# Re-timing of the statistics, projection and second-pass schedule in the pipelined cross-attention, with later query preparation in the warm-up slot

A Trainium2 kernel in raw Bass, reviewed for correctness before it was run.

## The reference

~~~python
import numpy as np
import jax
import jax.numpy as jnp
def _softmax(x, axis=-1):
    return jax.nn.softmax(x, axis=axis)
def _gelu(x):
    return jax.nn.gelu(x, approximate=True)
def _silu(x):
    return jax.nn.silu(x)
def _sigmoid(x):
    return jax.nn.sigmoid(x)
def _layernorm(x, axis=-1, eps=1e-05):
    m = jnp.mean(x, axis=axis, keepdims=True)
    v = jnp.var(x, axis=axis, keepdims=True)
    return (x - m) / jnp.sqrt(v + eps)
def _scatter_add(tgt, idx, src, axis=0):
    return tgt.at[idx].add(src)
def _segment_sum(src, seg, n):
    return jax.ops.segment_sum(src, seg, n)
kernel_name = 'mk_perceiver_d1_seqx_r4_72737c'
def setup_inputs(seed: int=0):
    np.random.seed(seed)
    _w = jnp.asarray
    def _rec_inputs():
        import jax
        import jax.numpy as jnp
        _rk = jax.random.key(seed)
        x = -0.0005207 + 1.001 * jax.random.normal(jax.random.fold_in(_rk, 1), (16, 64, 256), jnp.float32)
        _lenS = 64 - jax.random.randint(jax.random.fold_in(_rk, 7), (16,), 0, max(1, 64 // 4) + 1, jnp.int32)
        _lenS2 = 1601 - jax.random.randint(jax.random.fold_in(_rk, 8), (16,), 0, max(1, 1601 // 4) + 1, jnp.int32)
        _ctx_1024P = jax.random.normal(jax.random.fold_in(_rk, 11), (16, 16, 256), jnp.float32)
        _ctx_1024c = jax.random.dirichlet(jax.random.fold_in(_rk, 511), 0.3 * jnp.ones((16,), jnp.float32), (16, 1601))
        _ctx_1024t = jnp.einsum('bsk,bkd->bsd', _ctx_1024c, _ctx_1024P)
        _ctx_1024t = _ctx_1024t * jax.lax.rsqrt(jnp.mean(jnp.square(_ctx_1024t)) + 1e-12) * 0.953939
        ctx_1024 = -0.000514642 + 1.00011 * (_ctx_1024t + 0.3 * jax.random.normal(jax.random.fold_in(_rk, 611), (16, 1601, 256), jnp.float32))
        return (x, ctx_1024)
    x, ctx_1024 = _rec_inputs()
    def _L0_xattn_setup():
        import jax, jax.numpy as jnp
        import numpy as np
        import math
        B, S, D, H = (1, 512, 256, 16)
        DK = D // H
        DH = 64
        LOG_T_MIN = math.log(0.1)
        LOG_T_MAX = math.log(10.0)
        def _linear(x, W, b):
            return x @ W.T + b
        key = jax.random.key(seed)
        ks = jax.random.split(key, 20)
        p = 0.02
        return {'query': jax.random.normal(ks[0], (B, S, D), jnp.float32), 'key': jax.random.normal(ks[1], (B, S, D), jnp.float32), 'value': jax.random.normal(ks[2], (B, S, D), jnp.float32), 'Wq': jax.random.normal(ks[3], (D, D), jnp.float32) * p, 'bq': jax.random.normal(ks[4], (D,), jnp.float32) * p, 'Wk': jax.random.normal(ks[5], (D, D), jnp.float32) * p, 'bk': jax.random.normal(ks[6], (D,), jnp.float32) * p, 'Wv': jax.random.normal(ks[7], (D, D), jnp.float32) * p, 'bv': jax.random.normal(ks[8], (D,), jnp.float32) * p, 'Wo': jax.random.normal(ks[9], (D, D), jnp.float32) * p, 'bo': jax.random.normal(ks[10], (D,), jnp.float32) * p, 'w1': jax.random.normal(ks[11], (DH, 3), jnp.float32) * 0.3, 'b1': jax.random.normal(ks[12], (DH,), jnp.float32) * 0.1, 'w2': jax.random.normal(ks[13], (DH, DH), jnp.float32) * 0.1, 'b2': jax.random.normal(ks[14], (DH,), jnp.float32) * 0.1, 'w3': jax.random.normal(ks[15], (1, DH), jnp.float32) * 0.1, 'b3': jnp.full((1,), (LOG_T_MIN + LOG_T_MAX) / 2, jnp.float32)}
    _L0_xattn_all = _L0_xattn_setup()
    _L0_xattn_in = {k: v for k, v in _L0_xattn_all.items() if k in ('Wq', 'bq', 'Wk', 'bk', 'Wv', 'bv', 'Wo', 'bo', 'w1', 'b1', 'w2', 'b2', 'w3', 'b3')}
    del _L0_xattn_all
    def _L0_attn_setup():
        import jax, jax.numpy as jnp
        import numpy as np
        B, S, DIM, SDIM = (4, 1024, 256, 64)
        key = jax.random.key(seed)
        ks = jax.random.split(key, 10)
        def lin(k, din, dout):
            return jax.random.normal(k, (din, dout), jnp.float32) / np.float32(np.sqrt(din))
        return {'x': jax.random.normal(ks[0], (B, S, DIM), jnp.float32), 'ln_g': jnp.ones((DIM,), jnp.float32), 'ln_b': jnp.zeros((DIM,), jnp.float32), 'mix_w': jax.random.normal(ks[1], (DIM, 1, 3), jnp.float32) * 0.3, 'mix_b': jnp.zeros((DIM,), jnp.float32), 'Wi': lin(ks[2], DIM, DIM), 'bi': jnp.zeros((DIM,), jnp.float32), 'Wsin': lin(ks[3], DIM, SDIM), 'bsin': jnp.zeros((SDIM,), jnp.float32), 'Wd': lin(ks[4], DIM, SDIM), 'bd': jnp.zeros((SDIM,), jnp.float32), 'Wsel': lin(ks[5], DIM, SDIM), 'bsel': jnp.zeros((SDIM,), jnp.float32), 'Wso': lin(ks[6], SDIM, DIM), 'bso': jnp.zeros((DIM,), jnp.float32), 'Wg': lin(ks[7], DIM, DIM), 'bg': jnp.zeros((DIM,), jnp.float32), 'Wout': lin(ks[8], DIM, DIM), 'bout': jnp.zeros((DIM,), jnp.float32)}
    _L0_attn_all = _L0_attn_setup()
    _L0_attn_in = {k: v for k, v in _L0_attn_all.items() if k in ('ln_g', 'ln_b', 'mix_w', 'mix_b', 'Wi', 'bi', 'Wsin', 'bsin', 'Wd', 'bd', 'Wsel', 'bsel', 'Wso', 'bso', 'Wg', 'bg', 'Wout', 'bout')}
    del _L0_attn_all
    def _L0_ffn_setup():
        import jax, jax.numpy as jnp
        import numpy as np
        BLOCK = 16
        _GRID = jnp.array([0.0, 0.5, 1.0, 1.5, 2.0, 3.0, 4.0, 6.0], dtype=jnp.float32)
        _MID = jnp.array([0.25, 0.75, 1.25, 1.75, 2.5, 3.5, 5.0], dtype=jnp.float32)
        def fp4_quant_dequant(x):
            shape = x.shape
            xb = x.reshape(shape[:-1] + (shape[-1] // BLOCK, BLOCK))
            scale = jnp.max(jnp.abs(xb), axis=-1, keepdims=True) / 6.0
            scale = jnp.maximum(scale, jnp.float32(1e-12))
            xn = xb / scale
            idx = jnp.searchsorted(_MID, jnp.abs(xn))
            q = _GRID[idx] * jnp.sign(xn) * scale
            return q.reshape(shape)
        def fp4_linear(x, w):
            xq = fp4_quant_dequant(x)
            wq = fp4_quant_dequant(w)
            return jnp.einsum('bsk,nk->bsn', xq, wq)
        key = jax.random.key(seed)
        k1, k2, k3, k4 = jax.random.split(key, 4)
        H, I = (256, 704)
        x = jax.random.normal(k1, (4, 1024, H), dtype=jnp.float32)
        w_gate = jax.random.normal(k2, (I, H), dtype=jnp.float32) * 0.02
        w_up = jax.random.normal(k3, (I, H), dtype=jnp.float32) * 0.02
        w_down = jax.random.normal(k4, (H, I), dtype=jnp.float32) * 0.02
        return {'x': x, 'w_gate': w_gate, 'w_up': w_up, 'w_down': w_down}
    _L0_ffn_all = _L0_ffn_setup()
    _L0_ffn_in = {k: v for k, v in _L0_ffn_all.items() if k in ('w_gate', 'w_up', 'w_down')}
    del _L0_ffn_all
    return {'x': x, 'ctx_1024': ctx_1024, 'L0_xattn_Wq': _L0_xattn_in['Wq'], 'L0_xattn_bq': _L0_xattn_in['bq'], 'L0_xattn_Wk': _L0_xattn_in['Wk'], 'L0_xattn_bk': _L0_xattn_in['bk'], 'L0_xattn_Wv': _L0_xattn_in['Wv'], 'L0_xattn_bv': _L0_xattn_in['bv'], 'L0_xattn_Wo': _L0_xattn_in['Wo'], 'L0_xattn_bo': _L0_xattn_in['bo'], 'L0_xattn_w1': _L0_xattn_in['w1'], 'L0_xattn_b1': _L0_xattn_in['b1'], 'L0_xattn_w2': _L0_xattn_in['w2'], 'L0_xattn_b2': _L0_xattn_in['b2'], 'L0_xattn_w3': _L0_xattn_in['w3'], 'L0_xattn_b3': _L0_xattn_in['b3'], 'L0_attn_ln_g': _L0_attn_in['ln_g'], 'L0_attn_ln_b': _L0_attn_in['ln_b'], 'L0_attn_mix_w': _L0_attn_in['mix_w'], 'L0_attn_mix_b': _L0_attn_in['mix_b'], 'L0_attn_Wi': _L0_attn_in['Wi'], 'L0_attn_bi': _L0_attn_in['bi'], 'L0_attn_Wsin': _L0_attn_in['Wsin'], 'L0_attn_bsin': _L0_attn_in['bsin'], 'L0_attn_Wd': _L0_attn_in['Wd'], 'L0_attn_bd': _L0_attn_in['bd'], 'L0_attn_Wsel': _L0_attn_in['Wsel'], 'L0_attn_bsel': _L0_attn_in['bsel'], 'L0_attn_Wso': _L0_attn_in['Wso'], 'L0_attn_bso': _L0_attn_in['bso'], 'L0_attn_Wg': _L0_attn_in['Wg'], 'L0_attn_bg': _L0_attn_in['bg'], 'L0_attn_Wout': _L0_attn_in['Wout'], 'L0_attn_bout': _L0_attn_in['bout'], 'L0_ffn_w_gate': _L0_ffn_in['w_gate'], 'L0_ffn_w_up': _L0_ffn_in['w_up'], 'L0_ffn_w_down': _L0_ffn_in['w_down']}
def reference(x, ctx_1024, L0_xattn_Wq, L0_xattn_bq, L0_xattn_Wk, L0_xattn_bk, L0_xattn_Wv, L0_xattn_bv, L0_xattn_Wo, L0_xattn_bo, L0_xattn_w1, L0_xattn_b1, L0_xattn_w2, L0_xattn_b2, L0_xattn_w3, L0_xattn_b3, L0_attn_ln_g, L0_attn_ln_b, L0_attn_mix_w, L0_attn_mix_b, L0_attn_Wi, L0_attn_bi, L0_attn_Wsin, L0_attn_bsin, L0_attn_Wd, L0_attn_bd, L0_attn_Wsel, L0_attn_bsel, L0_attn_Wso, L0_attn_bso, L0_attn_Wg, L0_attn_bg, L0_attn_Wout, L0_attn_bout, L0_ffn_w_gate, L0_ffn_w_up, L0_ffn_w_down):
    import jax
    import jax.numpy as jnp
    def _L0_xattn_ref(query, key, value, Wq, bq, Wk, bk, Wv, bv, Wo, bo, w1, b1, w2, b2, w3, b3):
        import jax, jax.numpy as jnp
        import numpy as np
        import math
        B, S, D, H = (1, 512, 256, 16)
        DK = D // H
        DH = 64
        LOG_T_MIN = math.log(0.1)
        LOG_T_MAX = math.log(10.0)
        def _linear(x, W, b):
            return x @ W.T + b
        b, sq, d = query.shape
        sk = key.shape[1]
        h, dk = (H, DK)
        Q = _linear(query, Wq, bq).reshape(b, sq, h, dk).transpose(0, 2, 1, 3)
        K = _linear(key, Wk, bk).reshape(b, sk, h, dk).transpose(0, 2, 1, 3)
        V = _linear(value, Wv, bv).reshape(b, sk, h, dk).transpose(0, 2, 1, 3)
        qk = jnp.einsum('bhqd,bhkd->bhqk', Q, K)
        scores = qk / math.sqrt(dk)
        mean_sim = scores.mean(axis=(-2, -1))
        max_sim = scores.max(axis=-1).mean(axis=-1)
        probs = jax.nn.softmax(scores, axis=-1)
        entropy_proxy = jnp.var(probs, axis=-1, ddof=1).mean(axis=-1)
        feats = jnp.stack([mean_sim, max_sim, entropy_proxy], axis=-1)
        hidden = jax.nn.gelu(_linear(feats, w1, b1), approximate=False)
        hidden = jax.nn.gelu(_linear(hidden, w2, b2), approximate=False)
        log_t = jnp.clip(_linear(hidden, w3, b3), LOG_T_MIN, LOG_T_MAX)
        t = jnp.exp(log_t)[..., None]
        attn_scores = qk / (2.0 * t)
        attn = jax.nn.softmax(attn_scores, axis=-1)
        attn = jnp.nan_to_num(attn, nan=0.0)
        out = jnp.einsum('bhqk,bhkd->bhqd', attn, V)
        out = out.transpose(0, 2, 1, 3).reshape(b, sq, d)
        return _linear(out, Wo, bo)
    def _L0_attn_ref(x, ln_g, ln_b, mix_w, mix_b, Wi, bi, Wsin, bsin, Wd, bd, Wsel, bsel, Wso, bso, Wg, bg, Wout, bout):
        import jax, jax.numpy as jnp
        import numpy as np
        B, S, DIM, SDIM = (4, 1024, 256, 64)
        eps = 1e-05
        mu = jnp.mean(x, axis=-1, keepdims=True)
        var = jnp.mean(jnp.square(x - mu), axis=-1, keepdims=True)
        h = (x - mu) * jax.lax.rsqrt(var + eps) * ln_g + ln_b
        hc = jnp.transpose(h, (0, 2, 1))
        mixed = jax.lax.conv_general_dilated(hc, mix_w, window_strides=(1,), padding=[(1, 1)], dimension_numbers=('NCH', 'OIH', 'NCH'), feature_group_count=hc.shape[1])
        mixed = jnp.transpose(mixed + mix_b[None, :, None], (0, 2, 1))
        u = jnp.tanh(mixed @ Wi + bi)
        x_state = jnp.tanh(mixed @ Wsin + bsin)
        decay = jax.nn.sigmoid(mixed @ Wd + bd)
        select = jax.nn.sigmoid(mixed @ Wsel + bsel)
        def step(state, inp):
            dt, xt = inp
            state = dt * state + (1.0 - dt) * xt
            return (state, state)
        init = jnp.zeros((x.shape[0], x_state.shape[-1]), x.dtype)
        _, states = jax.lax.scan(step, init, (jnp.swapaxes(decay, 0, 1), jnp.swapaxes(x_state, 0, 1)))
        states = jnp.swapaxes(states, 0, 1)
        y = select * states @ Wso + bso
        g = jax.nn.sigmoid(mixed @ Wg + bg)
        out = (g * y + (1.0 - g) * u) @ Wout + bout
        return x + out
    def _L0_ffn_ref(x, w_gate, w_up, w_down):
        import jax, jax.numpy as jnp
        import numpy as np
        BLOCK = 16
        _GRID = jnp.array([0.0, 0.5, 1.0, 1.5, 2.0, 3.0, 4.0, 6.0], dtype=jnp.float32)
        _MID = jnp.array([0.25, 0.75, 1.25, 1.75, 2.5, 3.5, 5.0], dtype=jnp.float32)
        def fp4_quant_dequant(x):
            shape = x.shape
            xb = x.reshape(shape[:-1] + (shape[-1] // BLOCK, BLOCK))
            scale = jnp.max(jnp.abs(xb), axis=-1, keepdims=True) / 6.0
            scale = jnp.maximum(scale, jnp.float32(1e-12))
            xn = xb / scale
            idx = jnp.searchsorted(_MID, jnp.abs(xn))
            q = _GRID[idx] * jnp.sign(xn) * scale
            return q.reshape(shape)
        def fp4_linear(x, w):
            xq = fp4_quant_dequant(x)
            wq = fp4_quant_dequant(w)
            return jnp.einsum('bsk,nk->bsn', xq, wq)
        gate = fp4_linear(x, w_gate)
        y = fp4_linear(x, w_up)
        h = jax.nn.silu(gate) * y
        return fp4_linear(h, w_down)
    x = x + _L0_xattn_ref(_layernorm(x, axis=-1), ctx_1024, ctx_1024, L0_xattn_Wq, L0_xattn_bq, L0_xattn_Wk, L0_xattn_bk, L0_xattn_Wv, L0_xattn_bv, L0_xattn_Wo, L0_xattn_bo, L0_xattn_w1, L0_xattn_b1, L0_xattn_w2, L0_xattn_b2, L0_xattn_w3, L0_xattn_b3)
    x = x + _L0_attn_ref(_layernorm(x, axis=-1), L0_attn_ln_g, L0_attn_ln_b, L0_attn_mix_w, L0_attn_mix_b, L0_attn_Wi, L0_attn_bi, L0_attn_Wsin, L0_attn_bsin, L0_attn_Wd, L0_attn_bd, L0_attn_Wsel, L0_attn_bsel, L0_attn_Wso, L0_attn_bso, L0_attn_Wg, L0_attn_bg, L0_attn_Wout, L0_attn_bout)
    x = x + _L0_ffn_ref(_layernorm(x, axis=-1), L0_ffn_w_gate, L0_ffn_w_up, L0_ffn_w_down)
    return x
_drawn_inputs = setup_inputs
def setup_inputs(seed=0):
    import zlib
    import numpy as np
    out = dict(_drawn_inputs(seed))
    spreads = {'L0_attn_ln_g': (1.0, 0.588),
     'L0_attn_ln_b': (0.0, 0.549),
     'L0_attn_mix_b': (0.0, 0.374),
     'L0_attn_bi': (0.0, 0.435),
     'L0_attn_bsin': (0.0, 0.8),
     'L0_attn_bd': (0.0, 0.8),
     'L0_attn_bsel': (0.0, 0.8),
     'L0_attn_bso': (0.0, 0.308),
     'L0_attn_bg': (0.0, 0.8),
     'L0_attn_bout': (0.0, 0.1)}
    factors = {'L0_xattn_Wq': 8.0,
     'L0_xattn_bq': 8.0,
     'L0_xattn_Wk': 8.0,
     'L0_xattn_bk': 8.0,
     'L0_xattn_bv': 8.0,
     'L0_xattn_bo': 2.713,
     'L0_xattn_w1': 8.0,
     'L0_xattn_b1': 8.0,
     'L0_xattn_w2': 8.0,
     'L0_xattn_b2': 8.0,
     'L0_xattn_w3': 8.0,
     'L0_attn_Wd': 5.172,
     'L0_attn_Wsel': 5.677,
     'L0_ffn_w_gate': 3.433,
     'L0_ffn_w_up': 3.032,
     'L0_ffn_w_down': 2.986}
    for name, (base, spread) in spreads.items():
        noise = np.random.default_rng([zlib.crc32(name.encode()), seed]).standard_normal(out[name].shape)
        drawn = base * np.exp(spread * noise) if base else spread * noise
        out[name] = jnp.asarray(drawn.astype(out[name].dtype))
    for name, factor in factors.items():
        out[name] = (out[name] * factor).astype(out[name].dtype)
    return out
~~~

## The kernel before

This version passed the check below.

Parts that the change does not touch are left out, as marked.

~~~python
from contextlib import ExitStack
import concourse.bass as bass
from concourse import mybir
ALU = mybir.AluOpType
ACT = mybir.ActivationFunctionType
AX = mybir.AxisListType
F32 = mybir.dt.float32
F32R = mybir.dt.float32r
I32 = mybir.dt.int32
P = 128
B = 16
SQ = 64
D = 256
DB = D // P
NTOK = B * SQ
TILES = NTOK // P
H = 16
HD = D // H
SK = 1601
NPAIR = H // 2
PPB = NPAIR // DB
QT4 = H // 4
TW = 4 * SQ
CH = [(0, 400), (400, 400), (800, 400), (1200, 401)]
NCH = len(CH)
CW = max(w for _, w in CH)
KTILES = (SK + P - 1) // P
KLAST = SK - (KTILES - 1) * P
GW = H // DB * SQ
S1U = NCH * NPAIR
S2U = KTILES * DB
VU = (KTILES + 1) // 2
DH = 64
SD = 64
FF = 704
FT = (FF + P - 1) // P
FLAST = FF - (FT - 1) * P
FC = FF // 2
QB = 16
EPS = 1e-5
NPR = 3
NKF = 3
LOG_T_MAX = 2.302585092994046
LOG_T_MIN = -LOG_T_MAX
STEPS = S1U
SQ_ACT = [u for u in range(S1U) if u % 4 == 3 or 1 <= u < 12]
SQ_DVE = [u for u in range(S1U) if u not in SQ_ACT]
HALF = P // 2
def key_ring(n):
    n -= NCH
    return n % NKF, NCH + (n - NKF if n >= NKF else (6, 7, 5)[n] - 2 * NCH)
def before(u):
    return (u - 3, 0) if u >= 3 else ((S1U - 3, S1U - 2, S1U - 1)[(u + 1) % 3], 1)
PJ_PLAN = [(1, ("v", 3, 0)), (4, ("m", 0)), (5.5, ("m", 1)), (6, ("m", 2)), (7, ("k", 2, 0, 0)), (9, ("k", 2, 1, 0)),
           (10, ("v", 4, 0)), (12, ("k", 3, 0, 0)), (14, ("k", 3, 1, 0)), (15, ("v", 5, 0)), (16, ("v", 6, 0)),
           (18, ("v", 0, 1)), (20, ("k", 0, 0, 1)), (22, ("k", 0, 1, 1)), (24, ("v", 1, 1)), (27, ("k", 1, 0, 1)),
           (29, ("k", 1, 1, 1)), (31, ("v", 2, 1))]
N_M = sum(w[0] == "m" for _, w in PJ_PLAN)
N_OLD = sum(w[0] != "m" and w[-1] == 0 for _, w in PJ_PLAN)
N_NEW = len(PJ_PLAN) - N_M - N_OLD
CTX_FIRST = {("v", 0, 1): 0, ("v", 1, 1): 1, ("v", 3, 0): 2, ("v", 4, 0): 3}
CTX_LAST = [("v", 1, 1), ("v", 3, 0), ("v", 4, 0), ("v", 6, 0)]
Q_AT = 12
MASK_AT = [13, 15]
S2_AT = [12 + v * 26 // (S2U - 1) for v in range(S2U)]
STATS_AT = [1, 3, 7, 8, 9]
W_AT, C_AT, GELU_AT = 2, 8, 5
DEN_AT = 9
FIN_AT = [10, 11]
Q2_AT = [9, 10]
COL = {}
for _n, _w in [("bq", 2), ("bk", 2), ("bv", 2), ("b1", 1), ("b2", 1), ("b3", 1), ("ln_g", 2), ("ln_b", 2),
               ("mix_w", 6), ("mix_b", 2), ("bi", 2), ("bsin", 1), ("bd", 1), ("bsel", 1), ("bso", 2), ("bg", 2)]:
    COL[_n] = sum(w for _, w in COL.values()), _w
NCOL = sum(w for _, w in COL.values())
CST = {"half": (0, 2), "par": (2, 2), "head": (4, QT4 * H)}
NCST = 4 + QT4 * H
QN = 10
WQ_CALLS = 6
WT_USES = 9
TL_USES = 15
NCONST, NLATE = 12, 8
SC_DIFF, SC_VAR, SC_CLIP, SC_Q2S, SC_N = 2, 11, 12, 17, 20
KS_N = 5
FIN_PV, FIN_N = 4, 7
SETUP_HALVES = 6
SETUP_MV = SETUP_LN = SETUP_HALVES + 2 * TILES
WQ_SLOT = {0: {2: 0, 8: 1, 14: 2, 20: 3}, 1: {10: 4, 16: 5}}
W_SLOT = {1: {8: 0, 11: 1, 14: 2, 17: 3, 20: 4, 23: 5}, 2: {8: 6, 11: 7, 14: 8}}
T_AT = {"wo": 12, "h_t": 18, "state": 21, "u": 23, "g": 25, "y": 27, "out": 29, "x_t": 36, "gate0": 38, "up0": 41,
        "gate1": 43, "up1": 46, "h_t0": 54, "h_t1": 56, "down": 58}
LN_AT = [14, 16, 31]
QUANT_AT = {LN_AT[2] + 1: (0, range(0, 5)), LN_AT[2] + 2: (0, range(5, 10)),
            **{T_AT["up1"] + 2 + i: (1, range(2 * i, 2 * i + 2)) for i in range(5)}}
TD_STEPS = ["x1a", "x1", "bn2", "ag2", "xin", "bn3", "base", "ag3", "h0", "c1g0", "c1g1", "c2g0", "c2g1", "c3g0",
            "c3g1", "dec", "dec2", "drive", "selh", "zero", "scan", "ss", "gg", "y0", "y1", "zm", "zt", "x2a", "x2",
            "bn4", "ag4", "xn4", "gate0", "up0", "gate1", "up1", "outs"]
TD = {n: i for i, n in enumerate(TD_STEPS)}
TD_N = len(TD_STEPS)
TA_STEPS = ["ht0", "ht1", "xst", "dec", "sel", "u0", "u1", "g0", "g1", "xq", "th0", "th1", "hq0", "hq1"]
TA = {n: i for i, n in enumerate(TA_STEPS)}
TA_N = len(TA_STEPS)
class Slot:
    def __init__(self, it, r, b=None):
        self.it, self.r, self.b = it, r, b
        self.first = 1 if b is None else 0
        self.par = r % 2
        self.tail = b is None or b >= 3
    def lin(self, k, c=0):
        return self.it * (2 * k) + (2 * k * self.first + k * self.r + c)
    def tile(self, k, c=0):
        return self.it * k + (c - k + k * self.first)
    def prev(self):
        if self.b is None:
            return Slot(self.it, self.r - 1)
        return Slot((self.b - 2) // 2, 1 + (self.b - 2) % 2, self.b - 1)
    def unit(self, step, lag):
        return (self, step - lag) if step >= lag else (self.prev(), STEPS + step - lag)
    def second(self, step, lag):
        at, s = (step - lag, self)
        if at < S2_AT[0]:
            at, s = STEPS + at, self.prev()
        return s, (S2_AT.index(at) if at in S2_AT else S2U)
    def td(self, name):
        return self.tile(TD_N, 1 if name is None else TD[name] + 2)
    def ta(self, name):
        return self.tile(TA_N, TA[name] + 1)
    def tl(self, use):
        return self.tile(TL_USES, use + 1)
    def qc(self, call):
        return self.tile(2 * QN, QN * (WQ_CALLS + call + 1))
    def q32(self, off):
        return self.it * 32 + 32 * ((self.r + off) // 2 + 1 + self.first)
    def has(self, lo, hi):
        return self.b is None or lo <= self.b <= hi
    def pj(self, n):
        if self.b is None:
            return self.lin(N_M + N_OLD + N_NEW, N_NEW + N_OLD + N_NEW - (N_M + N_OLD + N_NEW) + n)
        full = N_M + N_OLD + N_NEW
        if self.b == -1:
            return n
        if self.b == 0:
            return N_NEW + n
        if self.b <= B - 1:
            return N_NEW + N_OLD + N_NEW + full * (self.b - 1) + n
        return N_NEW + N_OLD + N_NEW + full * (B - 2) + N_M + N_OLD + n
    def after(self, what):
        return next(use + 1 for _, use, w in self.plan() if w == what)
    def plan(self):
        got = []
        for step, what in PJ_PLAN:
            if what[0] == "m":
                ok = self.has(1, B)
            elif what[-1] == 0:
                ok = self.has(0, B - 1)
            else:
                ok = self.has(-1, B - 2)
            if ok:
                got.append((step, self.pj(len(got)), what))
        return got
def need(eng, sem, value):
    if isinstance(value, int) and value <= 0:
        return
    eng.wait_ge(sem, value)
def run(eng, slot):
    for b in (-1, 0, 1, 2):
        slot(Slot((b - 1) // 2, 1 + (b - 1) % 2, b))
    with eng.Fori(0, B // 2 - 2) as it:
        slot(Slot(it, 1))
        slot(Slot(it, 2))
    for b in range(B - 1, B + 3):
        slot(Slot((b - 1) // 2, 1 + (b - 1) % 2, b))
def build(nc, t, q_dram, out):
    ctx = ExitStack()
    with ctx:
        def sb(name, shape, dt=F32):
            return ctx.enter_context(nc.sbuf_tensor(name, shape, dt))
        def ps(name):
            return ctx.enter_context(nc.psum_tensor(name, [P, 512], F32))
        def sem(name):
            return ctx.enter_context(nc.semaphore(name))
# ... lines 182 to 240 left out
        taken = [0]
        def part(n):
            taken[0] += n
            return late[:, taken[0] - n:taken[0]]
        xt, x1, xin, h0, x2 = (part(D) for _ in range(5))
        xn4, outs = xin, h0
        mixt, ut, gt, zt, xqt = (part(DB * P).rearrange("p (a b) -> p a b", b=P) for _ in range(5))
        rows = part(2 * D).rearrange("p (a b) -> p a b", b=D)
        th = part(FC)
        hb = part(FF)
        qa = sb("qa", [P, 3 * D])
        hqt = qa[:, :].rearrange("p (a b) -> p a b", b=P)
# ... lines 253 to 273 left out
        s1_full, s1_max, s1_exp, s1_sq = (sem(n) for n in ("s1_full", "s1_max", "s1_exp", "s1_sq"))
        qbd_ready = sem("qbd_ready")
        pj_full, pj_free = sem("pj_full"), sem("pj_free")
        ks_ready = sem("ks_ready")
# ... lines 278 to 296 left out
        def _(sp):
# ... lines 298 to 323 left out
            def slot(s):
                if s.tail and s.r == 1:
                    need(sp, wt_out, WT_USES)
                    need(sp, td, s.td(None))
                    sp.dma_start(xt[:, :], t["x"][span(s.tile(P), P), :]).then_inc(xt_in, 16)
                if s.has(0, B - 2):
                    for c, (lo, w) in enumerate(CH):
                        if c == NCH - 1:
                            if s.has(1, B):
                                need(sp, sc, s.lin(SC_N, SC_Q2S - SC_N))
                            load_queries(1 - s.par, s.lin(SQ, SQ))
# ... lines 335 to 341 left out
                if s.tail and s.r == 2:
                    need(sp, td, s.td("outs"))
                    sp.dma_start(out[span(s.tile(P), P), :], outs[:, :]).then_inc(out_done, 16)
# ... lines 345 to 347 left out
        def _(pe):
# ... lines 349 to 364 left out
            pe.wait_ge(setup_act, 8)
            def project(s, use, what):
                need(pe, pj_free, use)
                if what in CTX_FIRST:
# ... lines 369 to 396 left out
            def scores(s, u):
# ... lines 398 to 400 left out
                if u == 0:
                    need(pe, qbd_ready, s.lin(2, 2))
                if p in (0, NPAIR // DB):
                    n = 2 * c + (p > 0)
# ... lines 405 to 411 left out
                w += c == NCH - 1
                for part in range(2):
                    mm = nc.tensor.matmul(s1p[u % 3][:, 0:w], qbd[s.par][:, part, t4, P * j:P * j + P],
                                          kst[s.par][:, t4, lo:lo + w], start=(part == 0), stop=(part == 1))
                mm.then_inc(s1_full, 1)
            def scores2(s, v):
                k, g = v // DB, v % DB
                m = P if k < KTILES - 1 else KLAST
                if v == 0:
                    need(pe, q2_ready, s.lin(1, 0))
                    need(pe, q2_pool, s.lin(2, 0))
                need(pe, s2_exp, s.lin(S2U, v - 1 - S2U))
                nc.tensor.matmul(s2p[v % 2][0:m, :], ones_r[:, 0:m],
                                 shift[:, PPB * g:PPB * g + PPB, :].rearrange("p a b -> p (a b)"),
                                 start=True, stop=False, skip_group_check=True)
                for i in range(2):
                    t4 = 2 * g + i
                    for part in range(2):
                        mm = nc.tensor.matmul(s2p[v % 2][0:m, TW * i:TW * i + TW],
                                              kst[1 - s.par][:, t4, P * k:P * k + m], q2bd[:, part, t4, :],
                                              start=False, stop=(part == 1), skip_group_check=True)
                mm.then_inc(s2_full, 1)
            def probs(g, k):
                return acc[:, g, :] if k == 0 else pring[:, (DB * k + g - DB) % NPR, :]
            def values(s, v):
                k, g = v // DB, v % DB
                m = P if k < KTILES - 1 else KLAST
                if v == 0:
                    need(pe, fin_c, s.lin(FIN_N, FIN_PV - 2 * FIN_N))
                need(pe, s2_exp, s.lin(S2U, v + 1 - S2U))
                for j in range(PPB):
                    p = PPB * g + j
                    mm = nc.tensor.matmul(pvp[32 * j:32 * j + 32, P * g:P * g + P],
                                          vt[1 - s.par][0:m, k, 32 * p:32 * p + 32],
                                          probs(g, k)[0:m, P * j:P * j + P], start=(k == 0 and g == 0),
                                          stop=(k == KTILES - 1), skip_group_check=True)
                mm.then_inc(pv_done, 1)
            def denominators(s):
                need(pe, p_added, s.lin(S2U - DB, -(S2U - DB)))
                for j in range(PPB):
                    for g in range(DB):
# ... lines 453 to 558 left out
            def slot(s):
                plan = {step: (use, what) for step, use, what in s.plan()}
                for step in range(STEPS):
                    if step - 0.5 in plan:
                        project(s, *plan[step - 0.5])
                    if s.has(0, B - 1):
                        scores(s, step)
                    s_, v = s.second(step, 0)
                    if s_.has(1, B) and v < S2U:
                        scores2(s_, v)
                    s_, v = s.second(step, 2)
                    if s_.has(1, B) and v < S2U:
                        values(s_, v)
                    if step == DEN_AT and s.has(2, B + 1):
                        denominators(s)
                    if step in plan:
                        project(s, *plan[step])
                    if s.b in W_SLOT and step in W_SLOT[s.b]:
                        weights(W_SLOT[s.b][step])
                    if s.tail:
# ... lines 579 to 581 left out
        def _(act):
# ... lines 583 to 589 left out
            for k in range(4):
                g, half = k % 2, k // 2
                act.wait_ge(setup_pe, 4 + k + 1)
                nc.scalar.activation(qt[:, g, 512 * half:512 * half + 512], banks[k][:, :], ACT.Identity,
                                     bias=halves[:, 4 + g:5 + g], scale=0.25).then_inc(setup_act, 1)
            def project(s, use, what):
                if what[0] == "v" or what == ("m", 2):
                    return
# ... lines 598 to 604 left out
                lo, w = CH[c]
                if c == 0 and g == 0:
                    need(act, ks_ready, s.lin(KS_N, KS_N))
                n = 2 * NCH * off + 2 * c + g
# ... lines 609 to 613 left out
            def exp1(s, u):
# ... lines 615 to 618 left out
                if was in SQ_DVE:
                    need(act, s1_sq, s.lin(len(SQ_DVE), SQ_DVE.index(was) + 1 - len(SQ_DVE) * back))
                else:
                    need(act, s1_sqa, s.lin(len(SQ_ACT), SQ_ACT.index(was) + 1 - len(SQ_ACT) * back))
                nc.scalar.activation(ering[:, u % 3, 0:w], s1p[u % 3][:, 0:w], ACT.Exp,
                                     bias=negm[s.par][:, p, c:c + 1],
# ... lines 625 to 630 left out
            def exp2(s, v):
                k, g = v // DB, v % DB
                m = P if k < KTILES - 1 else KLAST
                need(act, s2_full, s.lin(S2U, v + 1 - S2U))
                if k == 0:
                    need(act, den_done, s.lin(1, -1))
                    dst = acc[:, g, :]
                else:
                    need(act, p_added, s.lin(S2U - DB, v - DB - NPR + 1 - (S2U - DB)))
                    need(act, pv_done, s.lin(S2U, (v - NPR if v - NPR >= DB else v - NPR - DB) + 1 - S2U))
                    dst = pring[0:m, (v - DB) % NPR, :]
                nc.scalar.activation(dst, s2p[v % 2][0:m, :], ACT.Exp).then_inc(s2_exp, 1)
# ... lines 643 to 664 left out
                                             tlp[:, P * g:P * g + P].rearrange("p (b n) -> p b n", b=2), ACT.Identity,
                                             bias=col("ln_b", g), scale=col("ln_g", g)).then_inc(ta, 1)
                elif pos == T_AT["state"] + 1:
                    need(act, tl_full, s.tl(2))
                    for k, (b, sc_) in enumerate(((col("bsin", 0, SD), 1.0), (halves[0:SD, 0:1], 0.5),
                                                  (halves[0:SD, 1:2], 0.5))):
                        nc.scalar.activation(sdt[:, k, :], tlp[0:SD, P * k:P * k + P], ACT.Tanh, bias=b,
                                             scale=sc_).then_inc(ta, 1)
                elif pos == T_AT["u"] + 1:
                    need(act, tl_full, s.tl(3))
                    for g in range(DB):
                        nc.scalar.activation(ut[:, g, :], tlp[:, P * g:P * g + P], ACT.Tanh,
                                             bias=col("bi", g)).then_inc(ta, 1)
                elif pos == T_AT["g"] + 1:
                    need(act, tl_full, s.tl(4))
                    for g in range(DB):
                        nc.scalar.activation(gt[:, g, :], tlp[:, P * g:P * g + P], ACT.Tanh,
                                             bias=halves[:, 2 + g:3 + g], scale=0.5).then_inc(ta, 1)
                elif pos == T_AT["x_t"] + 1:
                    need(act, tl_full, s.tl(7))
                    nc.scalar.activation(xqt[:, :, :].rearrange("p a b -> p (a b)"), tlp[:, 0:D],
                                         ACT.Identity).then_inc(ta, 1)
                elif pos in (T_AT["gate0"] + 1, T_AT["gate1"] + 1):
                    c = 0 if pos == T_AT["gate0"] + 1 else 1
                    need(act, tl_full, s.tl(8 + 2 * c))
                    nc.scalar.activation(th[:, :], tlp[:, 0:FC], ACT.Tanh, scale=0.5).then_inc(ta, 1)
                elif pos == T_AT["h_t0"] + 1:
                    need(act, tl_full, s.tl(12))
                    nc.scalar.activation(hqt[:, 0:4, :].rearrange("p a b -> p (a b)"), tlp[:, :],
                                         ACT.Identity).then_inc(ta, 1)
                elif pos == T_AT["h_t1"] + 1:
                    need(act, tl_full, s.tl(13))
                    nc.scalar.activation(hqt[:, 4, :], tlp[:, 0:P], ACT.Identity)
                    nc.scalar.activation(hqt[0:FLAST, 5, :], tlp[0:FLAST, P:2 * P], ACT.Identity).then_inc(ta, 1)
            def slot(s):
                plan = {step: (use, what) for step, use, what in s.plan()}
                for step in range(STEPS):
                    if s.has(1, B) and step == W_AT:
                        need(act, sc, s.lin(SC_N, SC_DIFF - SC_N))
                        nc.scalar.activation(st[:, 1, :, :], st[:, 0, :, :], ACT.Exp).then_inc(w_ready, 1)
                    if s.has(1, B) and step == GELU_AT + 1:
                        project(s, *plan[GELU_AT + 0.5])
                    if s.has(1, B) and step == C_AT:
                        need(act, sc, s.lin(SC_N, SC_CLIP - SC_N))
                        nc.scalar.activation(lt[:, 2, :], lt[:, 1, :], ACT.Exp, scale=-1.0).then_inc(c_ready, 1)
                    s_, v = s.second(step, 1)
                    if s_.has(1, B) and v < S2U:
                        exp2(s_, v)
                    s_, u = s.unit(step, 1)
                    if s_.has(0, B - 1):
                        exp1(s_, u)
                    s_, u = s.unit(step, 2)
                    if s_.has(0, B - 1) and u in SQ_ACT:
                        squares(s_, u)
                    s_, at = s.unit(step, 1)
                    uses = {step_: (use, what) for step_, use, what in s_.plan() if what[0] == "k"}
                    if at in uses:
                        project(s_, *uses[at])
                    if s.b in W_SLOT and step - 1 in W_SLOT[s.b]:
                        weights(W_SLOT[s.b][step - 1])
                    if s.tail:
                        tail(s, step + STEPS * (s.r - 1))
                    if s.has(1, B) and step == GELU_AT:
                        project(s, *plan[GELU_AT - 1])
            run(act, slot)
        @block.gpsimd
        def _(pool):
            nc.gpsimd.memset(powh[:, :], -0.5)
            nc.gpsimd.memset(epst[:, :], EPS).then_inc(setup_pool, 1)
            pool.wait_ge(setup_pool, 1)
            pool.wait_ge(setup, SETUP_MV)
            nc.gpsimd.tensor_tensor(rstd[:, :], mv[:, :, 1], epst[:, :], ALU.add).then_inc(setup_pool, 1)
            pool.wait_ge(setup_pool, 2)
            nc.gpsimd.tensor_tensor(rstd[:, :], rstd[:, :], powh[:, :], ALU.pow).then_inc(setup_pool, 1)
            def slot(s):
                for step in range(STEPS):
                    if step == Q2_AT[0] and s.has(1, B):
                        need(pool, sc, s.lin(SC_N, 0))
                        need(pool, s2_full, s.lin(S2U, -S2U))
                        nc.gpsimd.tensor_tensor(shift[:, :, :], ident[:, :].unsqueeze(1).to_broadcast([P, NPAIR, P]),
                                                r8[:, 2, :].unsqueeze(2).to_broadcast([P, NPAIR, P]),
                                                ALU.mult).then_inc(q2_pool, 1)
                    if step == Q2_AT[1] and s.has(1, B):
                        nc.gpsimd.tensor_tensor(
                            q2bd[:, 1, :, :].rearrange("p t (h q) -> p t h q", h=4),
                            q_lo[:, :, :].bitcast(F32).unsqueeze(2).to_broadcast([P, QT4, 4, SQ]),
                            blockmask[:, :].rearrange("p (h q) -> p h q", h=4).unsqueeze(1)
                            .to_broadcast([P, QT4, 4, SQ]), ALU.mult).then_inc(q2_pool, 1)
                    if step in MASK_AT and s.has(-1, B - 2):
                        part = MASK_AT.index(step)
                        need(pool, s1_full, s.lin(S1U, 0))
                        need(pool, q_split, s.lin(2, 3 + part))
                        nc.gpsimd.tensor_tensor(
                            qbd[1 - s.par][:, part, :, :].rearrange("p t (h q) -> p t h q", h=4),
                            (q_hi, q_lo)[part][:, :, :].bitcast(F32).unsqueeze(2).to_broadcast([P, QT4, 4, SQ]),
                            blockmask[:, :].rearrange("p (h q) -> p h q", h=4).unsqueeze(1)
                            .to_broadcast([P, QT4, 4, SQ]), ALU.mult).then_inc(qbd_ready, 1)
                    s_, v = s.second(step, 2)
                    if s_.has(1, B) and DB <= v < S2U:
                        k, g = v // DB, v % DB
                        m = P if k < KTILES - 1 else KLAST
                        need(pool, s2_exp, s_.lin(S2U, v + 1 - S2U))
                        if k == 1:
                            need(pool, pv_done, s_.lin(S2U, v - 1 - S2U))
                        else:
                            need(pool, p_added, s_.lin(S2U - DB, v - 3 - (S2U - DB)))
                        a = acc[0:m, g, :]
                        nc.gpsimd.tensor_tensor(a, a, pring[0:m, (v - DB) % NPR, :], ALU.add).then_inc(p_added, 1)
                    s_, at = s.unit(step, 2)
                    for at_, use, what in s_.plan():
                        if at_ == at and what[0] == "k":
                            _, ch, g, off = what
                            lo, w = CH[ch]
                            n = 2 * NCH * off + 2 * ch + g
                            k = kst[(s_.par + off) % 2]
                            need(pool, k_hi, s_.lin(2 * NCH, n + 1))
                            if s.has(1, B):
                                need(pool, q2_pool, s.lin(2, sum(at <= step for at in Q2_AT) - 2))
                            if s.has(-1, B - 2):
                                need(pool, qbd_ready, s.lin(2, 2 + sum(at < step for at in MASK_AT)))
                            if s.has(1, B):
                                n1, n2 = (sum(at + 2 <= k for at in S2_AT[DB:]) for k in (step, STEPS + step))
                                need(pool, p_added, s.lin(S2U - DB, n1 + n2 - 2 * (S2U - DB)))
                            nc.gpsimd.tensor_tensor(k[HALF:P, 2 * g, lo:lo + w], kf[0:HALF, key_ring(n)[0], 0:w],
                                                    k[0:HALF, 2 * g, lo:lo + w].bitcast(F32),
                                                    ALU.subtract).then_inc(k_lo, 1)
                            need(pool, k_lo, s_.lin(2 * NCH, n + 1))
                    pos = step + STEPS * (s.r - 1)
                    if s.tail and pos in LN_AT:
                        n = LN_AT.index(pos)
                        need(pool, td, s.td(("ag2", "ag3", "ag4")[n]))
                        nc.gpsimd.tensor_tensor(rstd[:, n:n + 1], mv[:, n, 1:2], epst[:, 0:1],
                                                ALU.add).then_inc(tg, 1)
                        need(pool, tg, s.tile(6, 2 * n + 1))
                        nc.gpsimd.tensor_tensor(rstd[:, n:n + 1], rstd[:, n:n + 1], powh[:, 0:1],
                                                ALU.pow).then_inc(tg, 1)
            run(pool, slot)
        @block.vector
        def _(dve):
            class Chain:
                def __init__(self, sem_, base):
                    self.sem, self.base, self.n = sem_, base, 0
                def __call__(self, ins, wait=True):
                    ins.then_inc(self.sem, 1)
                    self.n += 1
                    if wait:
                        dve.wait_ge(self.sem, self.base + self.n)
            c = Chain(setup, 0)
            nc.vector.memset(idle[:, :], 0.0).then_inc(td, 1)
            c(nc.vector.memset(ones[:, :], 1.0), False)
            c(nc.vector.memset(ht[:, :, :, :], 0.0), False)
            dve.wait_ge(consts_in, 16 * NCONST)
            c(nc.vector.tensor_scalar(ones_r[:, :], ident[:, :], 0.0, 1.0, ALU.mult, ALU.add), False)
            c(nc.vector.tensor_scalar(halves[:, 0:2], cols[:, COL["bd"][0]:COL["bd"][0] + 2], 0.5, None, ALU.mult), False)
            c(nc.vector.tensor_scalar(halves[:, 2:4], cols[:, COL["bg"][0]:COL["bg"][0] + 2], 0.5, None, ALU.mult), False)
            c(nc.vector.tensor_scalar(halves[:, 4:6], cols[:, COL["bq"][0]:COL["bq"][0] + 2], 0.25, None, ALU.mult), False)
            assert c.n == SETUP_HALVES
            for tt in range(TILES):
                c(nc.vector.bn_stats(bns[:, tt, :], xs[:, tt, :]), False)
            dve.wait_ge(setup, c.n)
            for tt in range(TILES):
# ... lines 826 to 884 left out
            def split_queries(s):
                need(dve, q_in[1 - s.par], s.q32(1))
                need(dve, qbd_ready, s.lin(2, 2))
                if s.has(1, B):
                    need(dve, q2_pool, s.lin(2, 0))
                q = Chain(q_split, s.lin(2, 2))
# ... lines 891 to 901 left out
            def squares(s, u):
# ... lines 903 to 905 left out
                nc.vector.tensor_tensor_reduce(e, e, e, 1.0, 0.0, ALU.mult, ALU.add,
                                               s2c[s.par][:, p, ch:ch + 1]).then_inc(s1_sq, 1)
            def statistics(s, part):
                par = 1 - s.par
                f, nm, ss1, ss2 = feat[par], negm[par], s1c[par], s2c[par]
                def wide(x):
                    return x.unsqueeze(2).to_broadcast([P, NPAIR, NCH])
                if part == 0:
                    c = Chain(sc, s.lin(SC_N, -SC_N))
                    need(dve, s1_sq, s.lin(len(SQ_DVE), 0))
# ... lines 916 to 918 left out
                    c(nc.vector.tensor_tensor(st[:, 0, :, :], wide(f[:, 1, :]), nm[:, :, :], ALU.subtract), False)
                elif part == 1:
                    c = Chain(sc, s.lin(SC_N, SC_DIFF - SC_N))
                    need(dve, w_ready, s.lin(1, 0))
# ... lines 923 to 932 left out
                    assert SC_DIFF + c.n == SC_VAR
                elif part == 2:
                    use = s.after(("m", 2)) - 1
                    need(dve, pj_full, use + 1)
# ... lines 937 to 941 left out
                    assert SC_VAR + c.n == SC_CLIP
                elif part == 3:
                    c = Chain(sc, s.lin(SC_N, SC_CLIP - SC_N))
                    need(dve, c_ready, s.lin(1, 0))
# ... lines 946 to 963 left out
                else:
                    nc.vector.tensor_tensor(
# ... lines 966 to 968 left out
                        .to_broadcast([P, QT4, 4, SQ]), ALU.mult).then_inc(q2_ready, 1)
            def project(s, use, what):
                if what[0] == "v":
                    _, w, off = what
# ... lines 973 to 979 left out
                elif what[0] == "k":
# ... lines 981 to 993 left out
                    if (ch, g) == (NCH - 1, 1):
# ... lines 995 to 1004 left out
                        assert c.n == KS_N
            def finish(s, part):
                if part == 1:
                    return divide(s)
                c = Chain(fin_c, s.lin(FIN_N, -2 * FIN_N))
# ... lines 1010 to 1026 left out
            def tail(s, pos):
                def chain(first):
                    return Chain(td, s.tile(TD_N, TD[first] + 1))
                if pos == T_AT["wo"] + 1:
                    need(dve, tl_full, s.tl(0))
                    need(dve, xt_in, s.tile(16, 16))
                    need(dve, out_done, s.tile(16, 16))
# ... lines 1034 to 1039 left out
                elif pos == LN_AT[0] + 1:
                    need(dve, tg, s.tile(6, 2))
# ... lines 1042 to 1047 left out
                elif pos == LN_AT[1] + 1:
                    need(dve, tg, s.tile(6, 4))
# ... lines 1050 to 1102 left out
                elif pos == LN_AT[2] + 1:
                    need(dve, tg, s.tile(6, 6))
# ... lines 1105 to 1108 left out
                    k = 0 if pos == T_AT["gate0"] + 2 else 1
                    need(dve, ta, s.ta(("th0", "th1")[k]))
                    c = chain(("gate0", "gate1")[k])
                    c(nc.vector.scalar_tensor_tensor(out=hb[:, FC * k:FC * k + FC], in0=th[:, :], scalar=1.0,
                                                     in1=tlp[:, 0:FC], op0=ALU.add, op1=ALU.mult))
                elif pos in (T_AT["up0"] + 1, T_AT["up1"] + 1):
                    k = 0 if pos == T_AT["up0"] + 1 else 1
                    need(dve, tl_full, s.tl(9 + 2 * k))
                    c = chain(("up0", "up1")[k])
                    h_ = hb[:, FC * k:FC * k + FC]
                    c(nc.vector.scalar_tensor_tensor(out=h_, in0=h_, scalar=0.5, in1=tlp[:, 0:FC], op0=ALU.mult,
                                                     op1=ALU.mult))
                elif pos == T_AT["down"] + 1:
                    need(dve, tl_full, s.tl(14))
                    c = chain("outs")
                    c(nc.vector.tensor_tensor(outs[:, :], tlp[:, 0:D], x2[:, :], ALU.add), False)
                if pos in QUANT_AT:
                    call, ops = QUANT_AT[pos]
                    v = (xn4, hb)[call]
                    if ops[0] == 0:
                        need(dve, td, s.td(("xn4", "up1")[call]))
                    quantize(blocks16(v[:, :]), v.shape[1] // QB, s.tile(2 * QN, QN * (WQ_CALLS + call)), ops)
            def slot(s):
                for step in range(STEPS):
                    s_, at = s.unit(step, 1)
                    for at_, use, what in s_.plan():
                        if at_ == at and what[0] == "v":
                            project(s_, use, what)
                    if s.has(0, B - 1):
                        maxima(s, step)
                    s_, u = s.unit(step, 2)
                    if s_.has(0, B - 1) and u in SQ_DVE:
                        squares(s_, u)
                    s_, at = s.unit(step, 2)
                    for at_, use, what in s_.plan():
                        if at_ == at and what[0] == "k":
                            project(s_, use, what)
                    if s.has(1, B) and step in STATS_AT:
                        statistics(s, STATS_AT.index(step))
                    if s.has(2, B + 1) and step in FIN_AT:
                        finish(s, FIN_AT.index(step))
                    if step == Q_AT and s.has(-1, B - 2):
                        split_queries(s)
                    if s.b in WQ_SLOT and step in WQ_SLOT[s.b]:
                        weights(WQ_SLOT[s.b][step])
                    if s.tail:
                        tail(s, step + STEPS * (s.r - 1))
            run(dve, slot)
def kernel(**inputs):
    import numpy as np
    import concourse.bacc as bacc
    from concourse.bass_utils import run_bass_kernel_spmd
    arrays = layout(inputs, np)
    nc = bacc.Bacc("TRN2", target_bir_lowering=False, num_devices=1)
    t = {n: nc.dram_tensor(f"in_{n}", a.shape, mybir.dt.from_np(a.dtype), kind="ExternalInput").ap()
         for n, a in arrays.items()}
    q_dram = nc.dram_tensor("q_dram", (D, NTOK), F32, kind="Internal").ap()
    out = nc.dram_tensor("out_y", (NTOK, D), F32, kind="ExternalOutput").ap()
    build(nc, t, q_dram, out)
    r = run_bass_kernel_spmd(nc, [{f"in_{n}": a for n, a in arrays.items()}], core_ids=[0])
    return r.results[0]["out_y"].reshape(B, SQ, D)
def layout(inputs, np):
    v = {n: np.asarray(a) for n, a in inputs.items()}
    x_, a_ = "L0_xattn_", "L0_attn_"
    def c(a):
        return np.ascontiguousarray(a)
    def column(a):
        a = a.reshape(-1)
        if a.size == 1:
            return np.broadcast_to(a.reshape(1, 1), (P, 1))
        if a.size < P:
            return np.concatenate([a, np.zeros(P - a.size, a.dtype)]).reshape(P, 1)
        return a.reshape(-1, P).T
    mix = v[a_ + "mix_w"].reshape(DB, P, 3).transpose(1, 0, 2).reshape(P, 3 * DB)
    vec = {"bq": x_ + "bq", "bk": x_ + "bk", "bv": x_ + "bv", "b1": x_ + "b1", "b2": x_ + "b2", "b3": x_ + "b3",
           "ln_g": a_ + "ln_g", "ln_b": a_ + "ln_b", "mix_b": a_ + "mix_b", "bi": a_ + "bi", "bsin": a_ + "bsin",
           "bd": a_ + "bd", "bsel": a_ + "bsel", "bso": a_ + "bso", "bg": a_ + "bg"}
    p = np.arange(P)
    head = np.zeros((P, QT4, 2, NPAIR), np.float32)
    for g in range(QT4):
        for j in range(2):
            for i in range(2):
                head[:, g, i, 2 * g + j] = p % HALF // HD == 2 * j + i
# ... lines 1192 to 1212 left out
~~~

## The change

The change moves the temperature MLP's second and third matmuls to whole steps after the scores. It then shifts the dependent statistics, rescaled queries, second-pass scores and most key/value projections one step later, which gives the second pass an even one-unit-per-step cadence. In the warm-up slot the first query split and its two masks move to steps 23, 25 and 26, so that Vector and Pool do not stall early on the query load while projections could run. Semaphore counts per slot stay the same; only the issue positions change.

~~~diff
--- before.py
+++ after.py
@@ -50,25 +50,26 @@
     n -= NCH
     return n % NKF, NCH + (n - NKF if n >= NKF else (6, 7, 5)[n] - 2 * NCH)
 def before(u):
     return (u - 3, 0) if u >= 3 else ((S1U - 3, S1U - 2, S1U - 1)[(u + 1) % 3], 1)
-PJ_PLAN = [(1, ("v", 3, 0)), (4, ("m", 0)), (5.5, ("m", 1)), (6, ("m", 2)), (7, ("k", 2, 0, 0)), (9, ("k", 2, 1, 0)),
-           (10, ("v", 4, 0)), (12, ("k", 3, 0, 0)), (14, ("k", 3, 1, 0)), (15, ("v", 5, 0)), (16, ("v", 6, 0)),
-           (18, ("v", 0, 1)), (20, ("k", 0, 0, 1)), (22, ("k", 0, 1, 1)), (24, ("v", 1, 1)), (27, ("k", 1, 0, 1)),
+PJ_PLAN = [(1, ("v", 3, 0)), (4, ("m", 0)), (6, ("m", 1)), (7, ("m", 2)), (8, ("k", 2, 0, 0)), (10, ("k", 2, 1, 0)),
+           (11, ("v", 4, 0)), (13, ("k", 3, 0, 0)), (15, ("k", 3, 1, 0)), (16, ("v", 5, 0)), (17, ("v", 6, 0)),
+           (19, ("v", 0, 1)), (21, ("k", 0, 0, 1)), (23, ("k", 0, 1, 1)), (25, ("v", 1, 1)), (27, ("k", 1, 0, 1)),
            (29, ("k", 1, 1, 1)), (31, ("v", 2, 1))]
 N_M = sum(w[0] == "m" for _, w in PJ_PLAN)
 N_OLD = sum(w[0] != "m" and w[-1] == 0 for _, w in PJ_PLAN)
 N_NEW = len(PJ_PLAN) - N_M - N_OLD
 CTX_FIRST = {("v", 0, 1): 0, ("v", 1, 1): 1, ("v", 3, 0): 2, ("v", 4, 0): 3}
 CTX_LAST = [("v", 1, 1), ("v", 3, 0), ("v", 4, 0), ("v", 6, 0)]
 Q_AT = 12
 MASK_AT = [13, 15]
-S2_AT = [12 + v * 26 // (S2U - 1) for v in range(S2U)]
-STATS_AT = [1, 3, 7, 8, 9]
-W_AT, C_AT, GELU_AT = 2, 8, 5
+Q_AT0, MASK_AT0 = 23, [25, 26]
+S2_AT = [13 + v * 25 // (S2U - 1) for v in range(S2U)]
+STATS_AT = [1, 3, 8, 9, 10]
+W_AT, C_AT, GELU_AT = 2, 9, 5
 DEN_AT = 9
 FIN_AT = [10, 11]
-Q2_AT = [9, 10]
+Q2_AT = [10, 11]
 COL = {}
 for _n, _w in [("bq", 2), ("bk", 2), ("bv", 2), ("b1", 1), ("b2", 1), ("b3", 1), ("ln_g", 2), ("ln_b", 2),
                ("mix_w", 6), ("mix_b", 2), ("bi", 2), ("bsin", 1), ("bd", 1), ("bsel", 1), ("bso", 2), ("bg", 2)]:
     COL[_n] = sum(w for _, w in COL.values()), _w
@@ -130,8 +131,12 @@
     def qc(self, call):
         return self.tile(2 * QN, QN * (WQ_CALLS + call + 1))
     def q32(self, off):
         return self.it * 32 + 32 * ((self.r + off) // 2 + 1 + self.first)
+    def q_at(self):
+        return Q_AT0 if self.b == -1 else Q_AT
+    def mask_at(self):
+        return MASK_AT0 if self.b == -1 else MASK_AT
     def has(self, lo, hi):
         return self.b is None or lo <= self.b <= hi
     def pj(self, n):
         if self.b is None:
@@ -702,9 +707,9 @@
                     if s.has(1, B) and step == W_AT:
                         need(act, sc, s.lin(SC_N, SC_DIFF - SC_N))
                         nc.scalar.activation(st[:, 1, :, :], st[:, 0, :, :], ACT.Exp).then_inc(w_ready, 1)
                     if s.has(1, B) and step == GELU_AT + 1:
-                        project(s, *plan[GELU_AT + 0.5])
+                        project(s, *plan[GELU_AT + 1])
                     if s.has(1, B) and step == C_AT:
                         need(act, sc, s.lin(SC_N, SC_CLIP - SC_N))
                         nc.scalar.activation(lt[:, 2, :], lt[:, 1, :], ACT.Exp, scale=-1.0).then_inc(c_ready, 1)
                     s_, v = s.second(step, 1)
@@ -749,10 +754,10 @@
                             q2bd[:, 1, :, :].rearrange("p t (h q) -> p t h q", h=4),
                             q_lo[:, :, :].bitcast(F32).unsqueeze(2).to_broadcast([P, QT4, 4, SQ]),
                             blockmask[:, :].rearrange("p (h q) -> p h q", h=4).unsqueeze(1)
                             .to_broadcast([P, QT4, 4, SQ]), ALU.mult).then_inc(q2_pool, 1)
-                    if step in MASK_AT and s.has(-1, B - 2):
-                        part = MASK_AT.index(step)
+                    if step in s.mask_at() and s.has(-1, B - 2):
+                        part = s.mask_at().index(step)
                         need(pool, s1_full, s.lin(S1U, 0))
                         need(pool, q_split, s.lin(2, 3 + part))
                         nc.gpsimd.tensor_tensor(
                             qbd[1 - s.par][:, part, :, :].rearrange("p t (h q) -> p t h q", h=4),
@@ -780,9 +785,9 @@
                             need(pool, k_hi, s_.lin(2 * NCH, n + 1))
                             if s.has(1, B):
                                 need(pool, q2_pool, s.lin(2, sum(at <= step for at in Q2_AT) - 2))
                             if s.has(-1, B - 2):
-                                need(pool, qbd_ready, s.lin(2, 2 + sum(at < step for at in MASK_AT)))
+                                need(pool, qbd_ready, s.lin(2, 2 + sum(at < step for at in s.mask_at())))
                             if s.has(1, B):
                                 n1, n2 = (sum(at + 2 <= k for at in S2_AT[DB:]) for k in (step, STEPS + step))
                                 need(pool, p_added, s.lin(S2U - DB, n1 + n2 - 2 * (S2U - DB)))
                             nc.gpsimd.tensor_tensor(k[HALF:P, 2 * g, lo:lo + w], kf[0:HALF, key_ring(n)[0], 0:w],
@@ -1146,9 +1151,9 @@
                     if s.has(1, B) and step in STATS_AT:
                         statistics(s, STATS_AT.index(step))
                     if s.has(2, B + 1) and step in FIN_AT:
                         finish(s, FIN_AT.index(step))
-                    if step == Q_AT and s.has(-1, B - 2):
+                    if step == s.q_at() and s.has(-1, B - 2):
                         split_queries(s)
                     if s.b in WQ_SLOT and step in WQ_SLOT[s.b]:
                         weights(WQ_SLOT[s.b][step])
                     if s.tail:
~~~

## The check

The check is the build for the chip, then a run in the instruction-level simulator with its race detector on. The run must end, and the outputs must be finite and agree with the reference within bounds. The ways it can end:

A. it passes
B. a data race: two accesses to the same memory (SBUF, PSUM or DRAM) that nothing orders, a PSUM bank conflict among them
C. a semaphore race: a wait that different increments can meet, or an increment or clear that is not ordered with a wait and can change what the wait sees
D. deadlock or hang: instructions wait on each other for ever, whether the build finds the cycle, the simulator stops, or the run times out
E. NaN or inf turns up in an output or on the way
F. wrong values: finite, but they differ from the reference by more than the check allows
G. a read of memory that was never written or still holds another tile's data, or an access out of bounds
H. the build refuses the kernel: no space, an operand or instruction that the hardware rules do not allow, or a check of the builder such as low-precision accumulation
I. the chip stops the program with an error

## The review, before the run

**Counts.** `PJ_PLAN` keeps its order and its 3 + 8 + 7 entries, so `pj(n)` and `after()` give the same values. `S2_AT` is now 13..38, 26 values, and `second()` wraps at `S2_AT[0]`. Unit 25 still falls on step 6 of the next slot.

**MLP handoff (deadlock risk).**
- PE issues m0 at step 4, and ACT consumes it at the end of step 5.
- PE issues m1 at step 6, after `scores(6)`, `scores2(25)` and `values(23)`. Those need exp1(3), from ACT step 4, and `s2_exp` 24, where exp2(23) runs in ACT step 5.
- ACT waits for m1 at the start of step 6, so no cycle forms. The key `plan[GELU_AT + 1]` is 6 and exists, also in slot 16.
- m2 runs at PE step 7, and Vector part 2 at step 8 releases the bank for k20 at PE step 8.
- `C_AT` = 9 waits for Vector step 8. Vector part 3 at step 9 waits for the start of ACT step 9.

**Second pass start.** `sc` is complete at Vector step 9. Pool writes `shift` at 10 and `q2bd[:, 1]` at 11, and Vector writes `q2bd[:, 0]` at 10. PE reads them at 13 behind `q2_ready` and `q2_pool`. The previous slot's last `scores2` was at step 6, and Pool checks it with `s2_full`.

**`kst` reuse.** Chunk 0 of the next sample overwrites tiles 0–3.
- Group 0's last read is v=6 at step 19 and k00 is at 21. Group 1's is v=7 at 20 and k01 is at 23.
- For chunk 1, v=12 at 25 precedes k10 at 27, and v=13 at 26 precedes k11 at 29.
- k20 at step 8 follows step 6.
- The reads precede the projection in PE order, and consumers wait on the projection.

**`vt` reuse.** v0 at 19 follows values(3) at 18. v1 at 25 follows values(7) at 22. v2 at 31 follows values(11) at 26. v6 at 17 follows values(25) at 8.

**`pring`, `acc`, denominators.** The last Pool add is at step 8 and `DEN_AT` is 9. `values(0)` at 15 waits on `fin_c` from Vector step 10. The `p_added` formula is built from `S2_AT`: at step 17 in slot 1 it gives 1, the add just issued.

**Projection bank.** The tight pairs keep their old distances: k21 10 to v4 11, k31 15 to v5 16, v5 16 to v6 17. Vector drains "v" before `maxima`, so v5 frees in time.

**Warm-up slot.**
- For b=-1, `q_split` starts at 0. Vector splits at 23 and Pool masks at 25 and 26.
- Pool's k00 at 23 and k01 at 25 ask for `qbd_ready` 0, and those at 29 and 31 ask for 2. Leaving the old list in that sum would have deadlocked; it was changed too.
- Slot 0's `scores(0)` needs `qbd_ready` 2, and its split at 12 also needs 2. Both are reached.

**Query buffers.** `split_queries` waits for `q2_pool` of this slot, now complete after Pool step 11, before it rewrites `q_hi`/`q_lo` at 12. The query load can follow v4's release at PE step 11 without needing Vector's step 12 split.

**Least trusted place.** Pool's key remainder writes partitions 64–127 from 0–63, and the code waits for earlier Pool work around it.
- The mask term is `sum(at < step ...)`, where the `Q2_AT` term uses `<=`. Before, no mask shared a step with a key op.
- Now mask 1 and k30 share step 15, and mask 0 and k01 share step 25 of the warm-up slot. The key op therefore starts with a mask in flight, and in tail slots perhaps also the step-14 `rstd` power.
- The Trainium skill's GPSIMD Engine Reference says consecutive Pool instructions do not synchronise the cores. That matters only if data is shared.
- The mask reads `q_hi`/`q_lo` and `blockmask` and writes `qbd`. The key op touches only `kf` and `kst`. `qbd` readers and `split_queries`, which rewrites `q_lo`, have their own `qbd_ready` waits.
- The intermediate `qbd_ready` wait now has two increments outstanding. Both come from one engine in order, as with `p_added` in the version that passed.

Numerics are untouched: the same operations run on the same operands.

Chances: A 74%, B 8%, C 5%, D 6%, E 1%, F 3%, G 1%, H 1%, I 1%.

Forecast: A

## The result

The version failed with a data race.

~~~text
RaceCondition: Serialization hazard (Pool instruction with Q7 core 4 writing SBUF partitions 64-79 then Pool instruction with Q7 core 0 writing SBUF partitions 64-79): the earlier instruction is Pool instruction #11 and engine Pool is only synchronized with Pool instructions through #10 when the current instruction issues; two Q7 cores both reading, or both writing, the same 16 SBUF partitions at the same time can corrupt data and hang the Pool engine (seen on trn2 hardware). Make the Pool engine wait for the earlier instruction's completion before it issues the current one.
Earlier instruction:
I-6173 :  PL TensorTensor wait:S[q_split]>=1 out=[dt.float32r@qbd0_set:[[2048, 128], [1, 1024]]] in=[dt.float32@q_hi_set:[[256, 128], [64, 4], [0, 4], [1, 64]], dt.float32@blockmask_set:[[256, 128], [0, 4], [1, 256]]] op=AluOpType.mult  update:S[qbd_ready]++1
Current instruction:
I-6175 :  PL TensorTensor wait:S[k_hi]>=2 out=[dt.float32r@kst0_set+413316:[[6408, 64], [1, 400]]] in=[dt.float32@kf_set+802:[[1203, 64], [1, 400]], dt.float32@kst0_set+3204:[[6408, 64], [1, 400]]] op=AluOpType.subtract  update:S[k_lo]++1
~~~

## The repair

A later version passed the same check. Against the failing version:

~~~diff
--- before.py
+++ after.py
@@ -777,22 +777,24 @@
                         nc.gpsimd.tensor_tensor(a, a, pring[0:m, (v - DB) % NPR, :], ALU.add).then_inc(p_added, 1)
                     s_, at = s.unit(step, 2)
                     for at_, use, what in s_.plan():
                         if at_ == at and what[0] == "k":
                             _, ch, g, off = what
                             lo, w = CH[ch]
                             n = 2 * NCH * off + 2 * ch + g
                             k = kst[(s_.par + off) % 2]
                             need(pool, k_hi, s_.lin(2 * NCH, n + 1))
+                            if s.tail and s.r == 1:
+                                need(pool, tg, s.tile(6, 2 * sum(at < step for at in LN_AT)))
                             if s.has(1, B):
                                 need(pool, q2_pool, s.lin(2, sum(at <= step for at in Q2_AT) - 2))
                             if s.has(-1, B - 2):
-                                need(pool, qbd_ready, s.lin(2, 2 + sum(at < step for at in s.mask_at())))
+                                need(pool, qbd_ready, s.lin(2, 2 + sum(at <= step for at in s.mask_at())))
                             if s.has(1, B):
                                 n1, n2 = (sum(at + 2 <= k for at in S2_AT[DB:]) for k in (step, STEPS + step))
                                 need(pool, p_added, s.lin(S2U - DB, n1 + n2 - 2 * (S2U - DB)))
                             nc.gpsimd.tensor_tensor(k[HALF:P, 2 * g, lo:lo + w], kf[0:HALF, key_ring(n)[0], 0:w],
                                                     k[0:HALF, 2 * g, lo:lo + w].bitcast(F32),
                                                     ALU.subtract).then_inc(k_lo, 1)
                             need(pool, k_lo, s_.lin(2 * NCH, n + 1))
                     pos = step + STEPS * (s.r - 1)
                     if s.tail and pos in LN_AT:
~~~

## Which parts matter

Each of these was run through the same check:

- only the part of the repair at lines 786 to 786 (from `if s.has(1, B):`) of the failing version: failed with a data race, as before
- only the part of the repair at lines 789 to 789 (from `need(pool, qbd_ready, s.lin(2, 2 + sum(at < step for at in s.mask_at()`) of the failing version: failed with a data race, as before

## Why

The fault is a missing wait in front of the key remainder on Pool:

`need(pool, qbd_ready, s.lin(2, 2 + sum(at < step for at in s.mask_at())))`

That remainder reads partitions 0–63 (`kf[0:HALF, ...]`) and writes partitions 64–127 (`k[HALF:P, ...]`). Core 0 therefore writes partitions 64–79, which core 4 writes in an ordinary 128-partition instruction such as a mask. The tool objects to two Q7 cores writing the same 16 partitions at once, whatever the addresses.

The sum counts only masks from earlier steps. Within a step the mask comes first in the code, then the key op, so a mask of the same step is issued but not counted. A key projected at PE step `at` reaches Pool at `at + 2`.

- Before the change, the key steps on Pool were 9, 11, 14, 16, 22, 24, 29 and 31. With masks at 13 and 15 nothing coincided, so `<` was enough.
- After it, the key steps are 10, 12, 15, 17, 23, 25, 29 and 31. `MASK_AT` still holds 15, and `MASK_AT0` is `[25, 26]`. Step 15 collides in every slot with both ops, and step 25 collides in the warm-up slot.

The message is the warm-up case. For b = -1, `it` is -1 and `r` is 1.

- The mask of part 0 waits for `q_split` at -4 + 2 + 3 = 1 and writes `qbd[0]`, as printed.
- The key op with `k_hi` at -16 + 8 + n + 1 = 2 has n = 9, which is `("k", 0, 1, 1)`: PE step 23, Pool step 25.
- Its mask wait is -4 + 2 + 2 + 0 = 0, and `need` drops a value of 0. Nothing makes Pool wait for the mask just issued.

Repair, the mask wait: `at <= step` turns that 0 into 1, and at step 15 it asks for both masks. The semaphore is raised on the mask's completion, so this orders the two instructions and does not merely quiet the checker.

Repair, the added wait: `need(pool, tg, s.tile(6, 2 * sum(at < step for at in LN_AT)))` waits for the `rstd` powers, which also write all partitions. `LN_AT[0]` is 14, and one key op now stands at step 15. Where a mask is also issued at step 15, waiting for that later mask covers the power as well. Slot 15 has no mask (`s.has(-1, B - 2)`), yet it has the key op, and its first add comes only at step 17. There the power is left unordered without the `tg` wait. `<` is right here, because the power follows the key op in code order within a step.

The runs of parts decide that both lines are needed: each alone failed with a data race. With the `tg` line alone, the mask case stands unchanged. With `<=` alone, the arithmetic points to slot 15, but the message of that run is not shown.

The moves of `S2_AT`, `STATS_AT`, `C_AT`, `Q2_AT` and the `GELU_AT` lookup were kept and needed no repair. The key entries of `PJ_PLAN` and `MASK_AT0` created the coincidences, and the key op moved to step 15 also exposed the power of step 14 in slot 15.

## On a chip

Yes, by the tool message: it says such overlap "can corrupt data and hang the Pool engine (seen on trn2 hardware)". The Trainium skill's GPSIMD Engine Reference supports the precondition, that consecutive Pool instructions do not hold the eight cores together, but it describes stale reads rather than this overlap of writes. How often the harm would show in this kernel is not shown.

## The review in hindsight

The review found the exact place and then closed it wrongly. It named the `<` in the mask term, both shared steps (15, and 25 in the warm-up slot), the mask in flight, and even the step-14 `rstd` power.

The step that went wrong is "That matters only if data is shared." It took for granted that Pool instructions conflict only over common bytes, and cleared the spot because `qbd` and `kst` are different tensors.

The code argued against that. The key op already waited on `q2_pool`, `qbd_ready` and `p_added`, although it touches neither `q2bd`, `shift`, `qbd` nor `acc`. The first and last count work of the same step (`at <= step`, `at + 2 <= k`), and a `k_lo` wait follows each key op. Waits with no shared data suggest that Pool is meant to be drained around the one instruction whose output partitions differ from its input partitions. With that purpose, leaving out a mask of the same step is a hole.

"The intermediate `qbd_ready` wait now has two increments outstanding" also looked at the count and not at what the wait protects. In the warm-up slot the review itself computed `qbd_ready` 0 for k01 at step 25, which is no wait at all. B was given 8%.

## What to carry to other kernels

When a schedule is re-timed, list the Pool instructions in code order within each step and recompute every wait whose count uses `at < step`. Check the edge slots on their own, because a fence that covers older work by accident, such as a later mask, may be absent there. A wait on a semaphore whose data the instruction never touches may have such a purpose; find it before calling the wait irrelevant.
